# Layer-norm tail of a graph-layer kernel: per-block scratch tensors reduced from two slots to one, with the Vector/Pool handshake adjusted

A Trainium2 kernel in raw Bass, reviewed for correctness before it was run.

## The reference

~~~python
import numpy as np
import jax
import jax.numpy as jnp
def _softmax(x, axis=-1):
    return jax.nn.softmax(x, axis=axis)
def _gelu(x):
    return jax.nn.gelu(x, approximate=True)
def _silu(x):
    return jax.nn.silu(x)
def _sigmoid(x):
    return jax.nn.sigmoid(x)
def _layernorm(x, axis=-1, eps=1e-05):
    m = jnp.mean(x, axis=axis, keepdims=True)
    v = jnp.var(x, axis=axis, keepdims=True)
    return (x - m) / jnp.sqrt(v + eps)
def _scatter_add(tgt, idx, src, axis=0):
    return tgt.at[idx].add(src)
def _segment_sum(src, seg, n):
    return jax.ops.segment_sum(src, seg, n)
kernel_name = 'mk_adj_resnorm_d1_adj_r2_2981d6'
def setup_inputs(seed: int=0):
    np.random.seed(seed)
    _w = jnp.asarray
    def _rec_inputs():
        import jax
        import jax.numpy as jnp
        _gk = jax.random.key(seed)
        x = -0.000929 + 1 * jax.random.normal(jax.random.fold_in(_gk, 1), (8192, 64), jnp.float32)
        _w = (1.0 + jnp.arange(8192, dtype=jnp.float32)) ** (-0.5)
        _w = _w / _w.mean()
        _pij = jnp.clip(0.00195312 * _w[:, None] * _w[None, :], 0.0, 1.0)
        _a = jax.random.uniform(jax.random.fold_in(_gk, 2), (8192, 8192)) < _pij
        _a = jnp.logical_or(_a, jnp.eye(8192, dtype=bool))
        _af = _a.astype(jnp.float32)
        _af = _af * jax.random.uniform(jax.random.fold_in(_gk, 3), (8192, 8192), jnp.float32, 0.05, 1)
        adj = _af
        return (x, adj)
    x, adj = _rec_inputs()
    def _L0_gnn_setup():
        import jax, jax.numpy as jnp
        import numpy as np
        N = 8192
        F_IN = 64
        F_OUT = 64
        key = jax.random.key(seed)
        k1, k2, k3 = jax.random.split(key, 3)
        inp = jax.random.normal(k1, (N, F_IN), dtype=jnp.float32)
        adj = jax.random.uniform(k2, (N, N), dtype=jnp.float32)
        limit = np.sqrt(6.0 / (F_IN + F_OUT)).astype(np.float32)
        W = jax.random.uniform(k3, (F_IN, F_OUT), dtype=jnp.float32, minval=-limit, maxval=limit)
        b = jnp.zeros((F_OUT,), dtype=jnp.float32)
        return {'input': inp, 'adj': adj, 'W': W, 'b': b}
    _L0_gnn_all = _L0_gnn_setup()
    _L0_gnn_in = {k: v for k, v in _L0_gnn_all.items() if k in ('W', 'b')}
    del _L0_gnn_all
    return {'x': x, 'adj': adj, 'L0_gnn_W': _L0_gnn_in['W'], 'L0_gnn_b': _L0_gnn_in['b']}
def reference(x, adj, L0_gnn_W, L0_gnn_b):
    import jax
    import jax.numpy as jnp
    def _L0_gnn_ref(input, adj, W, b):
        import jax, jax.numpy as jnp
        import numpy as np
        N = 8192
        F_IN = 64
        F_OUT = 64
        h = input @ W
        out = adj @ h + b
        return out
    x = _layernorm(x + _L0_gnn_ref(x, adj, L0_gnn_W, L0_gnn_b), axis=-1)
    return x
_drawn_inputs = setup_inputs
def setup_inputs(seed=0):
    import zlib
    import numpy as np
    out = dict(_drawn_inputs(seed))
    spreads = {'L0_gnn_b': (0.0, 0.1)}
    factors = {}
    for name, (base, spread) in spreads.items():
        noise = np.random.default_rng([zlib.crc32(name.encode()), seed]).standard_normal(out[name].shape)
        drawn = base * np.exp(spread * noise) if base else spread * noise
        out[name] = jnp.asarray(drawn.astype(out[name].dtype))
    for name, factor in factors.items():
        out[name] = (out[name] * factor).astype(out[name].dtype)
    return out
~~~

## The kernel before

This version passed the check below.

~~~python
import concourse.bass as bass
from concourse import mybir
from contextlib import ExitStack
def gnn_residual_layernorm(nc: bass.Bass, x: bass.AP, adj: bass.AP, w: bass.AP, bias: bass.AP, out: bass.AP):
    fp32 = mybir.dt.float32
    ALU = mybir.AluOpType
    ACT = mybir.ActivationFunctionType
    P = 128
    SQ = 32
    NQ = P // SQ
    N, F = x.shape
    QUAD = N // NQ
    CHUNKS = QUAD // SQ
    ROWS = 512
    BLOCKS = N // ROWS
    SUB = ROWS // SQ
    TILES = ROWS // P
    WIDTH = 256
    PIECES = QUAD // WIDTH
    CPP = WIDTH // SQ
    CPT = CPP // 2
    RAW = 4
    TRN = 4
    PAIRS = CHUNKS // 2
    GROUP = 4
    GROUPS = PAIRS // GROUP
    EPS = 1e-5
    assert PIECES % RAW == 0 and PIECES % TRN == 0 and CHUNKS * F * 4 == CPP * ROWS * 4
    ctx = ExitStack()
    with ctx:
        def sb(name, shape):
            return ctx.enter_context(nc.sbuf_tensor(name, shape, fp32))
        def pb(name, shape):
            return ctx.enter_context(nc.psum_tensor(name, shape, fp32))
        def sem(name):
            return ctx.enter_context(nc.semaphore(name))
        raw = sb("raw", [P, RAW, SUB, WIDTH])
        trn = sb("trn", [P, TRN, CPP, SUB, SQ])
        h = sb("h", [P, CHUNKS, F])
        x_chunks = trn[:, TRN - 1, :, :, :].rearrange("p c s q -> p (c s q)")
        x_rows = sb("x_rows", [P, BLOCKS, TILES * F])
        x_t = sb("x_t", [P, 2, GROUP * P])
        w2 = sb("w2", [P, F])
        bias_all = sb("bias_all", [P, TILES, F])
        ident = sb("ident", [P, P])
        fold = sb("fold", [P, F])
        sum_t = sb("sum_t", [P, 2, ROWS])
        y = sb("y", [P, 2, TILES, F])
        centred = sb("centred", [P, 2, TILES, F])
        normed = sb("normed", [P, 2, TILES, F])
        stats = sb("stats", [P, 2, TILES, 6])
        moments = sb("moments", [P, 2, TILES, 2])
        var_eps = sb("var_eps", [P, 2, TILES])
        rstd = sb("rstd", [P, 2, TILES])
        minus_half = sb("minus_half", [P, TILES])
        eps = sb("eps", [P, TILES])
        acc = [pb(f"acc{i}", [P, ROWS]) for i in range(2)]
        rows_ps = pb("rows_ps", [P, TILES, F])
        xt_ps = acc
        h_ps = [[pb(f"h_ps{g}{e}", [P, GROUP * F]) for e in range(2)] for g in range(2)]
        x_landed = sem("x_landed")
        w_landed = sem("w_landed")
        bias_landed = sem("bias_landed")
        rows_landed = sem("rows_landed")
        piece_landed = [sem(f"piece_landed{i}") for i in range(RAW)]
        consts_zeroed = sem("consts_zeroed")
        consts_ready = sem("consts_ready")
        bias_added = sem("bias_added")
        x_transposed = sem("x_transposed")
        x_t_ready = sem("x_t_ready")
        h_done = sem("h_done")
        h_ready = sem("h_ready")
        half_ready = sem("half_ready")
        piece_used = sem("piece_used")
        sum_ready = sem("sum_ready")
        rows_ready = sem("rows_ready")
        y_ready = sem("y_ready")
        moments_ready = sem("moments_ready")
        var_eps_ready = sem("var_eps_ready")
        rstd_ready = sem("rstd_ready")
        centred_ready = sem("centred_ready")
        normed_ready = sem("normed_ready")
        stored = [sem(f"stored{i}") for i in range(2)]
        adj_v = adj.rearrange("(b s q) (a k w) -> b a k q s w", s=SUB, q=SQ, a=NQ, k=PIECES)
        x_v = x.rearrange("(a c r) k -> a r c k", a=NQ, r=SQ)
        x_rows_v = x.rearrange("(b p t) k -> p b (t k)", b=BLOCKS, t=TILES)
        out_v = out.rearrange("(b p t) k -> b p t k", b=BLOCKS, t=TILES)
        block = ctx.enter_context(nc.Block())
        def over_blocks(engine, body):
            for parity in range(2):
                body(parity, parity, True)
            with nc.Fori(1, BLOCKS // 2, 1, engines=[engine]) as i:
                for parity in range(2):
                    body(i * 2 + parity, parity, False)
        def load_quadrants(eng, b, k, first, quadrants):
            if not (first and k < RAW):
                eng.wait_ge(half_ready, (b * PIECES + k - RAW + 1) * 2)
            for a in quadrants:
                eng.dma_start(raw[a * SQ:(a + 1) * SQ, k % RAW, :, :], adj_v[b, a, k]).then_inc(
                    piece_landed[k % RAW], 16)
        @block.sync
        def _(sp):
            for a in range(NQ):
                sp.dma_start(x_chunks[a * SQ:(a + 1) * SQ, :].rearrange("p (c k) -> p c k", k=F),
                             x_v[a]).then_inc(x_landed, 16)
            def body(b, parity, peeled):
                first = peeled and parity == 0
                for k in range(PIECES):
                    load_quadrants(sp, b, k, first, (0, 1))
            over_blocks(mybir.EngineType.SP, body)
        @block.scalar
        def _(act):
            def keep_h(g):
                act.wait_ge(h_done, g + 1)
                for e in range(2):
                    last = nc.scalar.copy(
                        h[:, :, :].rearrange("p (g n e) f -> p g e n f", e=2, n=GROUP)[:, g, e],
                        h_ps[g % 2][e][:, :].rearrange("p (n f) -> p n f", f=F))
                last.then_inc(h_ready, 1)
            act.dma_start(w2[0:F, :], w).then_inc(w_landed, 16)
            act.dma_start(w2[F:2 * F, :], w).then_inc(w_landed, 16)
            for k in range(RAW):
                load_quadrants(act, 0, k, True, (2, 3))
            for g in range(GROUPS):
                act.wait_ge(x_transposed, g + 1)
                if g >= 2:
                    act.wait_ge(h_done, g - 1)
                nc.scalar.copy(x_t[:, g % 2, :], xt_ps[g % 2][:, :]).then_inc(x_t_ready, 1)
                if g >= 1:
                    keep_h(g - 1)
            keep_h(GROUPS - 1)
            def body(b, parity, peeled):
                first = peeled and parity == 0
                for k in range(PIECES):
                    if not (first and k < RAW):
                        load_quadrants(act, b, k, first, (2, 3))
                    if k == 6 and not first:
                        evacuate(b - 1, 1 - parity)
            def evacuate(b, parity):
                act.wait_ge(piece_used, (b + 1) * PIECES)
                nc.scalar.copy(sum_t[:, parity, :], acc[parity][:, :]).then_inc(sum_ready, 1)
            over_blocks(mybir.EngineType.Activation, body)
            evacuate(BLOCKS - 1, 1)
        @block.tensor
        def _(pe):
            pe.wait_ge(consts_ready, 1)
            pe.wait_ge(x_landed, 16 * NQ)
            pe.wait_ge(w_landed, 32)
            def h_group(g):
                pe.wait_ge(x_t_ready, g + 1)
                if g >= 2:
                    pe.wait_ge(h_ready, g - 1)
                for n in range(GROUP):
                    for e in range(2):
                        last = nc.tensor.matmul(h_ps[g % 2][e][:, n * F:(n + 1) * F],
                                                x_t[e * F:(e + 1) * F, g % 2, n * P:(n + 1) * P],
                                                w2[e * F:(e + 1) * F, :], start=True, stop=True)
                last.then_inc(h_done, 1)
            for g in range(GROUPS):
                if g >= 2:
                    pe.wait_ge(x_t_ready, g - 1)
                for n in range(GROUP):
                    at = (g * GROUP + n) * 2 * F
                    last = nc.tensor.transpose(xt_ps[g % 2][:, n * P:(n + 1) * P],
                                               x_chunks[:, at:at + 2 * F], ident[:, :])
                last.then_inc(x_transposed, 1)
                if g >= 1:
                    h_group(g - 1)
            h_group(GROUPS - 1)
            def body(b, parity, peeled):
                first = peeled and parity == 0
                for k in range(PIECES):
                    if first:
                        pe.wait_ge(h_ready, GROUPS)
                    if k == 0 and not peeled:
                        pe.wait_ge(sum_ready, b - 1)
                    for half in range(2):
                        pe.wait_ge(half_ready, (b * PIECES + k) * 2 + half + 1)
                        for c in range(CPT):
                            cc = half * CPT + c
                            chunk = k * CPP + cc
                            e = chunk % 2
                            last = nc.tensor.matmul(
                                acc[parity][e * F:(e + 1) * F, :], h[:, chunk, :],
                                trn[:, k % TRN, cc, :, :].rearrange("p s q -> p (s q)"),
                                start=(chunk < 2), stop=(chunk >= CHUNKS - 2))
                    last.then_inc(piece_used, 1)
                    if k == 3 and not first:
                        to_rows(b - 1, 1 - parity, peeled)
            def to_rows(b, parity, zeroth):
                pe.wait_ge(sum_ready, b + 1)
                if not zeroth:
                    pe.wait_ge(y_ready, b)
                for t in range(TILES):
                    last = nc.tensor.matmul(rows_ps[:, t, :],
                                            sum_t[:, parity, :].rearrange("m (p t) -> m t p", t=TILES)[:, t, :],
                                            fold[:, :], start=True, stop=True)
                last.then_inc(rows_ready, 1)
            over_blocks(mybir.EngineType.PE, body)
            to_rows(BLOCKS - 1, 1, False)
        @block.vector
        def _(dve):
            def add_rows(b, parity, zeroth):
                if not zeroth:
                    dve.wait_ge(centred_ready, b - 1)
                dve.wait_ge(rows_ready, b + 1)
                nc.vector.tensor_tensor(y[:, parity, :, :].rearrange("p t f -> p (t f)"),
                                        rows_ps[:, :, :].rearrange("p t f -> p (t f)"),
                                        x_rows[:, b, :], ALU.add).then_inc(y_ready, 1)
            def row_stats(b, parity):
                dve.wait_ge(y_ready, b + 1)
                for t in range(TILES):
                    nc.vector.bn_stats(stats[:, parity, t, :], y[:, parity, t, :])
            def row_moments(b, parity):
                dve.drain()
                for t in range(TILES):
                    last = nc.vector.bn_aggr(moments[:, parity, t, :], stats[:, parity, t, :])
                last.then_inc(moments_ready, 1)
            def body(b, parity, peeled):
                first = peeled and parity == 0
                for k in range(PIECES):
                    if first and k < RAW:
                        dve.wait_ge(piece_landed[k % RAW], 16 * NQ)
                    else:
                        dve.wait_ge(piece_landed[k % RAW], (b * (PIECES // RAW) + k // RAW + 1) * 16 * NQ)
                    if first and k == TRN - 1:
                        dve.wait_ge(x_transposed, GROUPS)
                    if not (first and k < TRN):
                        dve.wait_ge(piece_used, b * PIECES + k - TRN + 1)
                    for half in range(2):
                        c = half * CPT
                        nc.vector.transpose(
                            trn[:, k % TRN, c:c + CPT, :, :],
                            raw[:, k % RAW, :, c * SQ:(c + CPT) * SQ].rearrange("p s (c r) -> p c s r", r=SQ),
                        ).then_inc(half_ready, 1)
                    if not first:
                        if k == 4:
                            if peeled:
                                dve.wait_ge(bias_added, 1)
                            add_rows(b - 1, 1 - parity, peeled)
                        elif k == 5:
                            row_stats(b - 1, 1 - parity)
                        elif k == 6:
                            row_moments(b - 1, 1 - parity)
            over_blocks(mybir.EngineType.DVE, body)
            add_rows(BLOCKS - 1, 1, False)
            row_stats(BLOCKS - 1, 1)
            row_moments(BLOCKS - 1, 1)
        @block.gpsimd
        def _(pool):
            pool.memset(ident[:, :], 0.0).then_inc(consts_zeroed, 1)
            pool.memset(fold[:, :], 0.0).then_inc(consts_zeroed, 1)
            pool.memset(minus_half[:, :], -0.5).then_inc(consts_zeroed, 1)
            pool.memset(eps[:, :], EPS).then_inc(consts_zeroed, 1)
            pool.wait_ge(consts_zeroed, 4)
            pool.affine_select(out=ident[:, :], in_=ident[:, :], compare_op=ALU.not_equal, fill=1.0,
                               base=0, pattern=[[-1, P]], channel_multiplier=1).then_inc(consts_zeroed, 1)
            pool.affine_select(out=fold[:, :], in_=fold[:, :], compare_op=ALU.not_equal, fill=1.0,
                               base=0, pattern=[[-1, F]], channel_multiplier=1).then_inc(consts_zeroed, 1)
            pool.wait_ge(consts_zeroed, 6)
            pool.affine_select(out=fold[:, :], in_=fold[:, :], compare_op=ALU.not_equal, fill=1.0,
                               base=-F, pattern=[[-1, F]], channel_multiplier=1).then_inc(consts_ready, 1)
            pool.dma_start(bias_all[:, :, :], bias.rearrange("(a b f) -> a b f", a=1, b=1).to_broadcast([P, TILES, F])
                           ).then_inc(bias_landed, 16)
            pool.dma_start(x_rows[:, :, :], x_rows_v).then_inc(rows_landed, 16)
            pool.wait_ge(bias_landed, 16)
            pool.wait_ge(rows_landed, 16)
            for b in range(BLOCKS):
                last = pool.tensor_tensor(x_rows[:, b, :], x_rows[:, b, :],
                                          bias_all[:, :, :].rearrange("p t f -> p (t f)"), ALU.add)
            last.then_inc(bias_added, 1)
            def normalise(b, parity, first):
                pool.wait_ge(moments_ready, b + 1)
                pool.tensor_tensor(var_eps[:, parity, :], moments[:, parity, :, 1], eps[:, :],
                                   ALU.add).then_inc(var_eps_ready, 1)
                pool.wait_ge(var_eps_ready, b + 1)
                pool.tensor_tensor(rstd[:, parity, :], var_eps[:, parity, :], minus_half[:, :],
                                   ALU.pow).then_inc(rstd_ready, 1)
                pool.wait_ge(rstd_ready, b + 1)
                if not first:
                    pool.wait_ge(stored[parity], (b // 2) * 16)
                pool.tensor_tensor(centred[:, parity, :, :], y[:, parity, :, :],
                                   moments[:, parity, :, 0:1].to_broadcast([P, TILES, F]),
                                   ALU.subtract).then_inc(centred_ready, 1)
                pool.wait_ge(centred_ready, b + 1)
                pool.tensor_tensor(normed[:, parity, :, :], centred[:, parity, :, :],
                                   rstd[:, parity, :].rearrange("p (t a) -> p t a", a=1).to_broadcast([P, TILES, F]),
                                   ALU.mult).then_inc(normed_ready, 1)
                pool.wait_ge(normed_ready, b + 1)
                pool.dma_start(out_v[b], normed[:, parity, :, :]).then_inc(stored[parity], 16)
            normalise(0, 0, True)
            normalise(1, 1, True)
            with nc.Fori(1, BLOCKS // 2, 1, engines=[mybir.EngineType.Pool]) as i:
                for parity in range(2):
                    normalise(i * 2 + parity, parity, False)
            for parity in range(2):
                pool.wait_ge(stored[parity], BLOCKS // 2 * 16)
_INS = ['x', 'adj', 'L0_gnn_W', 'L0_gnn_b']
_OUTS = [((8192, 64), 'float32')]
def kernel(**inputs):
    import numpy as _np
    import concourse.bacc as _bacc
    from concourse import mybir as _mybir
    from concourse.bass_utils import run_bass_kernel_spmd as _run
    nc = _bacc.Bacc("TRN2", target_bir_lowering=False, num_devices=1)
    arrays, args = {}, []
    for name in _INS:
        a = _np.ascontiguousarray(inputs[name])
        arrays[f"in_{name}_dram"] = a
        args.append(nc.dram_tensor(f"in_{name}_dram", a.shape, _mybir.dt.from_np(a.dtype), kind="ExternalInput").ap())
    for i, (shape, dtype) in enumerate(_OUTS):
        dt = _mybir.dt.from_np(_np.dtype(dtype))
        args.append(nc.dram_tensor(f"out_{i}_dram", shape, dt, kind="ExternalOutput").ap())
    gnn_residual_layernorm(nc, *args)
    r = _run(nc, [arrays], core_ids=[0])
    return r.results[0]["out_0_dram"]
~~~

## The change

The kernel computes `adj @ (x @ W) + b`, adds the residual and normalises each row, in 16 blocks of 512 rows. The change keeps one copy of `y`, `centred`, `stats`, `moments`, `var_eps` and `rstd` instead of two selected by block parity, which saves SBUF. `add_rows` now waits for the previous block's centring rather than the one before it, so `y`, `stats` and `moments` are free before they are refilled. `normed` keeps two slots because its store is asynchronous.

~~~diff
--- before.py
+++ after.py
@@ -44,15 +44,15 @@
         bias_all = sb("bias_all", [P, TILES, F])
         ident = sb("ident", [P, P])
         fold = sb("fold", [P, F])
         sum_t = sb("sum_t", [P, 2, ROWS])
-        y = sb("y", [P, 2, TILES, F])
-        centred = sb("centred", [P, 2, TILES, F])
+        y = sb("y", [P, TILES, F])
+        centred = sb("centred", [P, TILES, F])
         normed = sb("normed", [P, 2, TILES, F])
-        stats = sb("stats", [P, 2, TILES, 6])
-        moments = sb("moments", [P, 2, TILES, 2])
-        var_eps = sb("var_eps", [P, 2, TILES])
-        rstd = sb("rstd", [P, 2, TILES])
+        stats = sb("stats", [P, TILES, 6])
+        moments = sb("moments", [P, TILES, 2])
+        var_eps = sb("var_eps", [P, TILES])
+        rstd = sb("rstd", [P, TILES])
         minus_half = sb("minus_half", [P, TILES])
         eps = sb("eps", [P, TILES])
         acc = [pb(f"acc{i}", [P, ROWS]) for i in range(2)]
         rows_ps = pb("rows_ps", [P, TILES, F])
@@ -199,23 +199,23 @@
             over_blocks(mybir.EngineType.PE, body)
             to_rows(BLOCKS - 1, 1, False)
         @block.vector
         def _(dve):
-            def add_rows(b, parity, zeroth):
+            def add_rows(b, zeroth):
                 if not zeroth:
-                    dve.wait_ge(centred_ready, b - 1)
+                    dve.wait_ge(centred_ready, b)
                 dve.wait_ge(rows_ready, b + 1)
-                nc.vector.tensor_tensor(y[:, parity, :, :].rearrange("p t f -> p (t f)"),
+                nc.vector.tensor_tensor(y[:, :, :].rearrange("p t f -> p (t f)"),
                                         rows_ps[:, :, :].rearrange("p t f -> p (t f)"),
                                         x_rows[:, b, :], ALU.add).then_inc(y_ready, 1)
-            def row_stats(b, parity):
+            def row_stats(b):
                 dve.wait_ge(y_ready, b + 1)
                 for t in range(TILES):
-                    nc.vector.bn_stats(stats[:, parity, t, :], y[:, parity, t, :])
-            def row_moments(b, parity):
+                    nc.vector.bn_stats(stats[:, t, :], y[:, t, :])
+            def row_moments(b):
                 dve.drain()
                 for t in range(TILES):
-                    last = nc.vector.bn_aggr(moments[:, parity, t, :], stats[:, parity, t, :])
+                    last = nc.vector.bn_aggr(moments[:, t, :], stats[:, t, :])
                 last.then_inc(moments_ready, 1)
             def body(b, parity, peeled):
                 first = peeled and parity == 0
                 for k in range(PIECES):
@@ -236,17 +236,17 @@
                     if not first:
                         if k == 4:
                             if peeled:
                                 dve.wait_ge(bias_added, 1)
-                            add_rows(b - 1, 1 - parity, peeled)
+                            add_rows(b - 1, peeled)
                         elif k == 5:
-                            row_stats(b - 1, 1 - parity)
+                            row_stats(b - 1)
                         elif k == 6:
-                            row_moments(b - 1, 1 - parity)
+                            row_moments(b - 1)
             over_blocks(mybir.EngineType.DVE, body)
-            add_rows(BLOCKS - 1, 1, False)
-            row_stats(BLOCKS - 1, 1)
-            row_moments(BLOCKS - 1, 1)
+            add_rows(BLOCKS - 1, False)
+            row_stats(BLOCKS - 1)
+            row_moments(BLOCKS - 1)
         @block.gpsimd
         def _(pool):
             pool.memset(ident[:, :], 0.0).then_inc(consts_zeroed, 1)
             pool.memset(fold[:, :], 0.0).then_inc(consts_zeroed, 1)
@@ -270,22 +270,22 @@
                                           bias_all[:, :, :].rearrange("p t f -> p (t f)"), ALU.add)
             last.then_inc(bias_added, 1)
             def normalise(b, parity, first):
                 pool.wait_ge(moments_ready, b + 1)
-                pool.tensor_tensor(var_eps[:, parity, :], moments[:, parity, :, 1], eps[:, :],
+                pool.tensor_tensor(var_eps[:, :], moments[:, :, 1], eps[:, :],
                                    ALU.add).then_inc(var_eps_ready, 1)
                 pool.wait_ge(var_eps_ready, b + 1)
-                pool.tensor_tensor(rstd[:, parity, :], var_eps[:, parity, :], minus_half[:, :],
+                pool.tensor_tensor(rstd[:, :], var_eps[:, :], minus_half[:, :],
                                    ALU.pow).then_inc(rstd_ready, 1)
                 pool.wait_ge(rstd_ready, b + 1)
                 if not first:
                     pool.wait_ge(stored[parity], (b // 2) * 16)
-                pool.tensor_tensor(centred[:, parity, :, :], y[:, parity, :, :],
-                                   moments[:, parity, :, 0:1].to_broadcast([P, TILES, F]),
+                pool.tensor_tensor(centred[:, :, :], y[:, :, :],
+                                   moments[:, :, 0:1].to_broadcast([P, TILES, F]),
                                    ALU.subtract).then_inc(centred_ready, 1)
                 pool.wait_ge(centred_ready, b + 1)
-                pool.tensor_tensor(normed[:, parity, :, :], centred[:, parity, :, :],
-                                   rstd[:, parity, :].rearrange("p (t a) -> p t a", a=1).to_broadcast([P, TILES, F]),
+                pool.tensor_tensor(normed[:, parity, :, :], centred[:, :, :],
+                                   rstd[:, :].rearrange("p (t a) -> p t a", a=1).to_broadcast([P, TILES, F]),
                                    ALU.mult).then_inc(normed_ready, 1)
                 pool.wait_ge(normed_ready, b + 1)
                 pool.dma_start(out_v[b], normed[:, parity, :, :]).then_inc(stored[parity], 16)
             normalise(0, 0, True)
~~~

## The check

The check is the build for the chip, then a run in the instruction-level simulator with its race detector on. The run must end, and the outputs must be finite and agree with the reference within bounds. The ways it can end:

A. it passes
B. a data race: two accesses to the same memory (SBUF, PSUM or DRAM) that nothing orders, a PSUM bank conflict among them
C. a semaphore race: a wait that different increments can meet, or an increment or clear that is not ordered with a wait and can change what the wait sees
D. deadlock or hang: instructions wait on each other for ever, whether the build finds the cycle, the simulator stops, or the run times out
E. NaN or inf turns up in an output or on the way
F. wrong values: finite, but they differ from the reference by more than the check allows
G. a read of memory that was never written or still holds another tile's data, or an access out of bounds
H. the build refuses the kernel: no space, an operand or instruction that the hardware rules do not allow, or a check of the builder such as low-precision accumulation
I. the chip stops the program with an error

## The review, before the run

The change removes a slot from six tensors. Each one therefore needs block b's write ordered after every access of block b-1, where b-2 was enough before.

**`y`.** The writer is `add_rows(b)` on Vector. The readers are `bn_stats` on Vector and the centring subtract on Pool.
- The new guard is `dve.wait_ge(centred_ready, b)`. `centred_ready` gets one increment per block, so the value b means that the subtract of block b-1 has completed.
- By number: `add_rows(1)` waits for 1, which is block 0's subtract. `add_rows(2)` waits for 2. The epilogue `add_rows(15)` waits for 15, which is block 14's subtract. `add_rows(0, True)` skips the wait and has no predecessor.
- The old value b-1 would have raced here, but the diff raises it.
- The `bn_stats` reads of block b-1 precede `dve.drain()`, which comes before that block's `bn_aggr`. They are finished too.

**`stats`.** It is written by `bn_stats(b)` and read by `bn_aggr(b-1)`.
- No drain now lies between block b-1's `bn_aggr` and block b's `bn_stats`. With two slots the slot's previous reader was block b-2's `bn_aggr`, and block b-1's drain lay between it and block b's `bn_stats`, so this is the place that deserves the least trust.
- A chain closes it. The last `bn_aggr` increments `moments_ready`, Pool waits `moments_ready >= b` for block b-1 and runs through to the subtract, and `add_rows(b)` waits on `centred_ready` before `row_stats(b)`.
- Only the fourth `bn_aggr` carries an increment. Pool already relied on that increment to read all four tiles' moments in the passing version, so it covers the earlier three.

**`moments`.** It is written by `bn_aggr(b)` and read by Pool twice, in the variance add and in the subtract.
- The subtract is the later read. It is issued only after `var_eps_ready` and `rstd_ready` reach block b-1's count, so `centred_ready >= b` implies that both reads are done.

**Pool-only tensors.** The Trainium skill's GPSIMD Engine Reference says that program order does not order the Q7 cores, so completion waits are the safe evidence.
- `var_eps(b)` overwrites what the power op of b-1 read. Pool passed `pool.wait_ge(rstd_ready, b + 1)` in that earlier call.
- `rstd(b)` and `centred(b)` overwrite what the multiply of b-1 read. Pool passed `pool.wait_ge(normed_ready, b + 1)` before that block's store.

**`normed`.** It still has two slots. `pool.wait_ge(stored[parity], (b // 2) * 16)` covers the store of b-2 and is unchanged.

**Deadlock.** In block b at `k == 4`, Vector executes `add_rows(b-1)` and waits for the subtract of b-2.
- That subtract needs `moments_ready >= b-1`, which Vector produced at `k == 6` of block b-1.
- It also needs the store of block b-4, which Pool issued earlier. Neither needs a later Vector instruction.
- `bias_added` comes before `normalise(0)` in Pool order, so block 1's wait on it is met.
- In the epilogue, moments of block 14 are made at `k == 6` of block 15, so the wait for 15 is reachable.
- Tensor's `pe.wait_ge(y_ready, b)` in `to_rows(b)` needs only `add_rows(b-1)`, which Vector runs one block earlier. The tighter wait costs overlap at most.

**Semaphore races.** `centred_ready` and `moments_ready` each have one incrementing engine. Every value is monotone, nothing clears them, and no two increments can satisfy the same wait in different orders.

**PSUM.** `rows_ps`, `acc` and `h_ps` are untouched. `rows_ps` reuse is still guarded by `y_ready`.

**Shapes.** `y[:, :, :]` flattens to [128, 256], which matches `x_rows[:, b, :]`. `stats[:, t, :]` is [128, 6] and `moments[:, t, :]` is [128, 2]. `moments[:, :, 0:1]` is [128, 4, 1] and broadcasts to [128, 4, 64]. `moments[:, :, 1]`, `var_eps`, `rstd`, `eps` and `minus_half` are all [128, 4]. No leftover `parity` index remains on a shrunk tensor, and all call sites of `add_rows`, `row_stats` and `row_moments` lose the argument.

**Loop expressions.** The symbolic wait value b is of a kind already used in `pe.wait_ge(y_ready, b)`.

**Uninitialised reads and numerics.** Every scratch element is rewritten in each block before it is read. The arithmetic is the same, and SBUF use falls.

Chances: A 95%, B 2%, C 0.5%, D 1%, E 0.3%, F 0.5%, G 0.2%, H 0.4%, I 0.1%.

Forecast: A.

## The result

The version passed the check.

## Which parts matter

Each of these was run through the same check:

- the change without its part at lines 48 to 54 (from `y = sb("y", [P, 2, TILES, F])`) of the kernel before: was refused by the build ("ValueError: Input dims and shape must have the same length. input_dims = [["p"], ["t"], ["f"]], input_shape = [128, 2, 4, 64] /   line 245, in _: over_blocks(mybir.EngineType.DVE, body) /   line 91, in over_blocks: body(parity, parity, True)")

## Why

The change works because each tensor that lost a slot has a wait or a chain of waits putting block b's write after block b-1's last access. The run was accepted with the race detector on. The chains below are read from the code.

**`y`.** `add_rows(b)` overwrites the tile that Pool's subtract of block b-1 reads. The guard is `dve.wait_ge(centred_ready, b)`. `centred_ready` rises by one per block, on the subtract itself, so the value b is reached only when the subtract of block b-1 has completed.

The slip that would have left this unordered is keeping the former `dve.wait_ge(centred_ready, b - 1)`. That value was right for two slots, where the previous tenant was block b-2. With one slot, `add_rows(1)` would wait for 0 and could write `y` while Pool still needed block 0's rows. That variant was not run.

**`moments`.** Pool reads it twice, in the variance add and in the subtract. The subtract is the later read and is issued only after `pool.wait_ge(rstd_ready, b + 1)`. The add and the power op have therefore completed by then, and `centred_ready` covers both reads. Vector passes its wait at `add_rows(b)`, ahead of `row_moments(b)` in its own order. If the guard had been tied to an earlier Pool step, such as `var_eps_ready`, the subtract's reads of `moments` and `y` would have been left uncovered (not run).

**`stats`.** With one slot, no drain lies between block b-1's `bn_aggr` and block b's `bn_stats`. One order runs through Pool. `last.then_inc(moments_ready, 1)` fires on the fourth `bn_aggr`, Pool waits on it in `normalise(b - 1)`, the subtract increments `centred_ready`, and `add_rows(b)` waits for that before `row_stats(b)`. That single increment, on the fourth `bn_aggr`, stands for the earlier three as well, as it already did for Pool's reads of all four tiles in the version before.

**`var_eps`, `rstd`, `centred`.** Only Pool touches these. The power op that reads `var_eps` is closed by the `rstd_ready` wait. The multiply that reads `rstd` and `centred` is closed by `pool.wait_ge(normed_ready, b + 1)`. Both waits stand in block b-1's call, before block b's. They were there before the change, so these tensors could drop to one slot with no new wait.

**`normed`.** It keeps two slots, because its reader is a store that may still be in flight when the next block begins. Its guard, `pool.wait_ge(stored[parity], (b // 2) * 16)`, matches two slots and was left alone.

**Progress.** Vector's wait inside `add_rows(b)` needs the subtract of block b-1. Its moments come from `row_moments(b - 1)`, which stands earlier in Vector's code order. The subtract also needs an older store that Pool has already issued. Neither needs a later Vector instruction, so there is no cycle.

**Shapes.** The one run with a part left out concerns these. With the declarations kept at two slots, the build refused the kernel: `y[:, :, :]` was then `[128, 2, 4, 64]`, against the three names in `"p t f -> p (t f)"`. Declarations and indexing must therefore change together, and this half-made edit stopped at build time.

The evidence does not settle whether the raised wait is strictly needed in the simulator, since no run kept the old value. It also does not show how much overlap the tighter wait costs.

## On a chip

The order on the first three tiles of `moments` rests on the increment of the fourth `bn_aggr` standing for the three before it. The Trainium skill's PSUM page calls the Vector queue strict FIFO, which supports this without stating the order of completion, and no chip run is shown.

## The review in hindsight

The forecast was right. The deciding step was to restate the whole question as "block b's write ordered after every access of block b-1, where b-2 was enough before" and then put numbers into the new guard: "`add_rows(1)` waits for 1, which is block 0's subtract."

The review also found the least obvious place, `stats`, where the drain that used to separate reader and writer no longer does. It closed that with the chain through `moments_ready` and `centred_ready` rather than by trusting Vector's program order alone.

Its check that "No leftover `parity` index remains on a shrunk tensor" bears on the same coupling that the run with the old declarations exposed at build time. No real flaw shows in the steps.

## What to carry to other kernels

When a buffer goes from two slots to one, recompute every wait that frees it: the previous tenant is now one trip back, so on a semaphore that rises by one per trip the required count rises by one. List all readers of the buffer and check that the count waited for cannot be reached until every one of them has completed; an increment on the last reader covers the others only where something orders them before it. For tensors used only on GpSimd, look for a completion wait between the last reader and the next writer, since the Trainium skill's GPSIMD Engine Reference says program order does not hold the Q7 cores apart. A rank mismatch between declaration and indexing may be refused by the build, as it was here; that refusal says nothing about the waits.
